# Rescheduling of the two attention layers: head order, stack-load semaphores in two parts, second-pass interleave, row squares and start-up waits

A Trainium2 kernel in raw Bass, reviewed for correctness before it was run.

## The reference

~~~python
import numpy as np
import jax
import jax.numpy as jnp
def _softmax(x, axis=-1):
    return jax.nn.softmax(x, axis=axis)
def _gelu(x):
    return jax.nn.gelu(x, approximate=True)
def _silu(x):
    return jax.nn.silu(x)
def _sigmoid(x):
    return jax.nn.sigmoid(x)
def _layernorm(x, axis=-1, eps=1e-05):
    m = jnp.mean(x, axis=axis, keepdims=True)
    v = jnp.var(x, axis=axis, keepdims=True)
    return (x - m) / jnp.sqrt(v + eps)
def _scatter_add(tgt, idx, src, axis=0):
    return tgt.at[idx].add(src)
def _segment_sum(src, seg, n):
    return jax.ops.segment_sum(src, seg, n)
kernel_name = 'mk_xattn_seq_d2_seqx_r4_04728d'
def setup_inputs(seed: int=0):
    np.random.seed(seed)
    _w = jnp.asarray
    def _rec_inputs():
        import jax
        import jax.numpy as jnp
        _rk = jax.random.key(seed)
        x = -0.0005146 + 1 * jax.random.normal(jax.random.fold_in(_rk, 1), (16, 256, 512), jnp.float32)
        _lenS = 256 - jax.random.randint(jax.random.fold_in(_rk, 7), (16,), 0, max(1, 256 // 4) + 1, jnp.int32)
        _lenS2 = 256 - jax.random.randint(jax.random.fold_in(_rk, 8), (16,), 0, max(1, 256 // 4) + 1, jnp.int32)
        _ctx_2048P = jax.random.normal(jax.random.fold_in(_rk, 11), (16, 16, 512), jnp.float32)
        _ctx_2048c = jax.random.dirichlet(jax.random.fold_in(_rk, 511), 0.3 * jnp.ones((16,), jnp.float32), (16, 256))
        _ctx_2048t = jnp.einsum('bsk,bkd->bsd', _ctx_2048c, _ctx_2048P)
        _ctx_2048t = _ctx_2048t * jax.lax.rsqrt(jnp.mean(jnp.square(_ctx_2048t)) + 1e-12) * 0.953939
        ctx_2048 = -0.000392918 + 0.999932 * (_ctx_2048t + 0.3 * jax.random.normal(jax.random.fold_in(_rk, 611), (16, 256, 512), jnp.float32))
        _validS = jnp.arange(256)[None, :] < _lenS[:, None]
        _validS2 = jnp.arange(256)[None, :] < _lenS2[:, None]
        _causal = jnp.tril(jnp.ones((256, 256), dtype=bool))
        mask_BxS2_ik0 = jnp.where(jnp.broadcast_to(_validS2[:, :], (16, 256)), 0, 1).astype(jnp.int32)
        mask_BxS2_bf1 = jnp.ones((16, 256), dtype=bool)
        return (x, ctx_2048, mask_BxS2_ik0, mask_BxS2_bf1)
    x, ctx_2048, mask_BxS2_ik0, mask_BxS2_bf1 = _rec_inputs()
    def _L0_xattn_setup():
        import jax, jax.numpy as jnp
        import numpy as np
        B, P, K, H, NH = (4, 512, 64, 512, 16)
        DH = H // NH
        EPS = 1e-06
        def rmsnorm(x, w):
            var = jnp.mean(jnp.square(x), axis=-1, keepdims=True)
            return x * jax.lax.rsqrt(var + EPS) * w
        key = jax.random.key(seed)
        ks = jax.random.split(key, 12)
        s = 0.02
        return {'x': jax.random.normal(ks[0], (B, P, H), jnp.float32), 'latents': jax.random.normal(ks[1], (B, K, H), jnp.float32), 'attention_mask': jax.random.randint(ks[2], (B, P), 0, 2, jnp.int32), 'q_w': s * jax.random.normal(ks[3], (H, H), jnp.float32), 'q_b': jnp.zeros((H,), jnp.float32), 'kv_w': s * jax.random.normal(ks[4], (H, 2 * H), jnp.float32), 'kv_b': jnp.zeros((2 * H,), jnp.float32), 'out_w': s * jax.random.normal(ks[5], (H, H), jnp.float32), 'out_b': jnp.zeros((H,), jnp.float32), 'postnorm_w': jnp.ones((H,), jnp.float32), 'mlp_w1': s * jax.random.normal(ks[6], (H, 4 * H), jnp.float32), 'mlp_b1': jnp.zeros((4 * H,), jnp.float32), 'mlp_w2': s * jax.random.normal(ks[7], (4 * H, H), jnp.float32), 'mlp_b2': jnp.zeros((H,), jnp.float32)}
    _L0_xattn_all = _L0_xattn_setup()
    _L0_xattn_in = {k: v for k, v in _L0_xattn_all.items() if k in ('q_w', 'q_b', 'kv_w', 'kv_b', 'out_w', 'out_b', 'postnorm_w', 'mlp_w1', 'mlp_b1', 'mlp_w2', 'mlp_b2')}
    del _L0_xattn_all
    def _L1_xattn_setup():
        import jax, jax.numpy as jnp
        import numpy as np
        HIDDEN = 512
        HEADS = 16
        HEAD_DIM = HIDDEN // HEADS
        LN_EPS = 1e-05
        GATE_INIT = 0.5
        def _layer_norm(x, gamma, beta):
            mu = jnp.mean(x, axis=-1, keepdims=True)
            var = jnp.mean(jnp.square(x - mu), axis=-1, keepdims=True)
            return (x - mu) * jax.lax.rsqrt(var + LN_EPS) * gamma + beta
        key = jax.random.key(seed)
        ks = jax.random.split(key, 8)
        B, T_TEXT, T_AUDIO = (4, 512, 375)
        s = 0.02
        return {'hidden_states': jax.random.normal(ks[0], (B, T_TEXT, HIDDEN), jnp.float32), 'audio_kv': jax.random.normal(ks[1], (B, T_AUDIO, HIDDEN), jnp.float32), 'audio_attention_mask': jnp.ones((B, T_AUDIO), dtype=bool), 'Wq': jax.random.normal(ks[2], (HIDDEN, HIDDEN), jnp.float32) * s, 'Wk': jax.random.normal(ks[3], (HIDDEN, HIDDEN), jnp.float32) * s, 'Wv': jax.random.normal(ks[4], (HIDDEN, HIDDEN), jnp.float32) * s, 'Wo': jax.random.normal(ks[5], (HIDDEN, HIDDEN), jnp.float32) * s, 'ln_gamma': jnp.ones((HIDDEN,), jnp.float32), 'ln_beta': jnp.zeros((HIDDEN,), jnp.float32), 'gate': jnp.array([GATE_INIT], jnp.float32)}
    _L1_xattn_all = _L1_xattn_setup()
    _L1_xattn_in = {k: v for k, v in _L1_xattn_all.items() if k in ('Wq', 'Wk', 'Wv', 'Wo', 'ln_gamma', 'ln_beta', 'gate')}
    del _L1_xattn_all
    return {'x': x, 'ctx_2048': ctx_2048, 'mask_BxS2_ik0': mask_BxS2_ik0, 'mask_BxS2_bf1': mask_BxS2_bf1, 'L0_xattn_q_w': _L0_xattn_in['q_w'], 'L0_xattn_q_b': _L0_xattn_in['q_b'], 'L0_xattn_kv_w': _L0_xattn_in['kv_w'], 'L0_xattn_kv_b': _L0_xattn_in['kv_b'], 'L0_xattn_out_w': _L0_xattn_in['out_w'], 'L0_xattn_out_b': _L0_xattn_in['out_b'], 'L0_xattn_postnorm_w': _L0_xattn_in['postnorm_w'], 'L0_xattn_mlp_w1': _L0_xattn_in['mlp_w1'], 'L0_xattn_mlp_b1': _L0_xattn_in['mlp_b1'], 'L0_xattn_mlp_w2': _L0_xattn_in['mlp_w2'], 'L0_xattn_mlp_b2': _L0_xattn_in['mlp_b2'], 'L1_xattn_Wq': _L1_xattn_in['Wq'], 'L1_xattn_Wk': _L1_xattn_in['Wk'], 'L1_xattn_Wv': _L1_xattn_in['Wv'], 'L1_xattn_Wo': _L1_xattn_in['Wo'], 'L1_xattn_ln_gamma': _L1_xattn_in['ln_gamma'], 'L1_xattn_ln_beta': _L1_xattn_in['ln_beta'], 'L1_xattn_gate': _L1_xattn_in['gate']}
def reference(x, ctx_2048, mask_BxS2_ik0, mask_BxS2_bf1, L0_xattn_q_w, L0_xattn_q_b, L0_xattn_kv_w, L0_xattn_kv_b, L0_xattn_out_w, L0_xattn_out_b, L0_xattn_postnorm_w, L0_xattn_mlp_w1, L0_xattn_mlp_b1, L0_xattn_mlp_w2, L0_xattn_mlp_b2, L1_xattn_Wq, L1_xattn_Wk, L1_xattn_Wv, L1_xattn_Wo, L1_xattn_ln_gamma, L1_xattn_ln_beta, L1_xattn_gate):
    import jax
    import jax.numpy as jnp
    def _L0_xattn_ref(x, latents, attention_mask, q_w, q_b, kv_w, kv_b, out_w, out_b, postnorm_w, mlp_w1, mlp_b1, mlp_w2, mlp_b2):
        import jax, jax.numpy as jnp
        import numpy as np
        B, P, K, H, NH = (4, 512, 64, 512, 16)
        DH = H // NH
        EPS = 1e-06
        def rmsnorm(x, w):
            var = jnp.mean(jnp.square(x), axis=-1, keepdims=True)
            return x * jax.lax.rsqrt(var + EPS) * w
        b, p, _ = x.shape
        k_len = latents.shape[1]
        residual = latents
        h = jnp.concatenate([x, latents], axis=1)
        q = (latents @ q_w + q_b).reshape(b, k_len, NH, DH)
        kv = (h @ kv_w + kv_b).reshape(b, p + k_len, NH, DH, 2)
        kmat, v = (kv[..., 0], kv[..., 1])
        attn = jnp.einsum('bkhd,bnhd->bhkn', q, kmat) / DH
        full_mask = jnp.concatenate([attention_mask.astype(bool), jnp.ones((b, k_len), bool)], axis=-1)
        attn = jnp.where(full_mask[:, None, None, :], attn, -jnp.inf)
        attn = jax.nn.softmax(attn.astype(jnp.float32), axis=-1).astype(q.dtype)
        attn_out = jnp.einsum('bhkn,bnhd->bkhd', attn, v).reshape(b, k_len, H)
        attn_out = attn_out @ out_w + out_b + residual
        out = rmsnorm(attn_out, postnorm_w)
        out = jax.nn.gelu(out @ mlp_w1 + mlp_b1) @ mlp_w2 + mlp_b2
        return out + residual
    def _L1_xattn_ref(hidden_states, audio_kv, audio_attention_mask, Wq, Wk, Wv, Wo, ln_gamma, ln_beta, gate):
        import jax, jax.numpy as jnp
        import numpy as np
        HIDDEN = 512
        HEADS = 16
        HEAD_DIM = HIDDEN // HEADS
        LN_EPS = 1e-05
        GATE_INIT = 0.5
        def _layer_norm(x, gamma, beta):
            mu = jnp.mean(x, axis=-1, keepdims=True)
            var = jnp.mean(jnp.square(x - mu), axis=-1, keepdims=True)
            return (x - mu) * jax.lax.rsqrt(var + LN_EPS) * gamma + beta
        B, Tt, D = hidden_states.shape
        Ta = audio_kv.shape[1]
        scale = HEAD_DIM ** (-0.5)
        a = _layer_norm(audio_kv, ln_gamma, ln_beta)
        Q = (hidden_states @ Wq.T).reshape(B, Tt, HEADS, HEAD_DIM).transpose(0, 2, 1, 3)
        K = (a @ Wk.T).reshape(B, Ta, HEADS, HEAD_DIM).transpose(0, 2, 1, 3)
        V = (a @ Wv.T).reshape(B, Ta, HEADS, HEAD_DIM).transpose(0, 2, 1, 3)
        scores = jnp.einsum('bhtd,bhsd->bhts', Q, K) * scale
        mask = audio_attention_mask[:, None, None, :]
        scores = jnp.where(mask, scores, jnp.float32(-jnp.inf))
        attn = jax.nn.softmax(scores, axis=-1)
        out = jnp.einsum('bhts,bhsd->bhtd', attn, V)
        out = out.transpose(0, 2, 1, 3).reshape(B, Tt, D)
        out = out @ Wo.T
        return hidden_states + jnp.tanh(gate) * out
    x = _L0_xattn_ref(ctx_2048, x, mask_BxS2_ik0, L0_xattn_q_w, L0_xattn_q_b, L0_xattn_kv_w, L0_xattn_kv_b, L0_xattn_out_w, L0_xattn_out_b, L0_xattn_postnorm_w, L0_xattn_mlp_w1, L0_xattn_mlp_b1, L0_xattn_mlp_w2, L0_xattn_mlp_b2)
    x = _L1_xattn_ref(x, ctx_2048, mask_BxS2_bf1, L1_xattn_Wq, L1_xattn_Wk, L1_xattn_Wv, L1_xattn_Wo, L1_xattn_ln_gamma, L1_xattn_ln_beta, L1_xattn_gate)
    return x
_drawn_inputs = setup_inputs
def setup_inputs(seed=0):
    import zlib
    import numpy as np
    out = dict(_drawn_inputs(seed))
    spreads = {'L0_xattn_q_b': (0.0, 0.8),
     'L0_xattn_kv_b': (0.0, 0.763),
     'L0_xattn_out_b': (0.0, 1.152),
     'L0_xattn_postnorm_w': (1.0, 0.2),
     'L0_xattn_mlp_b1': (0.0, 0.1),
     'L0_xattn_mlp_b2': (0.0, 0.1),
     'L1_xattn_ln_gamma': (1.0, 0.6),
     'L1_xattn_ln_beta': (0.0, 0.8)}
    factors = {'L0_xattn_q_w': 8.0,
     'L0_xattn_kv_w': 8.0,
     'L0_xattn_out_w': 5.05,
     'L1_xattn_Wq': 8.0,
     'L1_xattn_Wk': 8.0}
    for name, (base, spread) in spreads.items():
        noise = np.random.default_rng([zlib.crc32(name.encode()), seed]).standard_normal(out[name].shape)
        drawn = base * np.exp(spread * noise) if base else spread * noise
        out[name] = jnp.asarray(drawn.astype(out[name].dtype))
    for name, factor in factors.items():
        out[name] = (out[name] * factor).astype(out[name].dtype)
    return out
~~~

## The kernel before

This version passed the check below.

Parts that the change does not touch are left out, as marked.

~~~python
import concourse.bass as bass
from concourse import mybir
import itertools
from contextlib import ExitStack
F32 = mybir.dt.float32
F32R = mybir.dt.float32r
ALU = mybir.AluOpType
ACT = mybir.ActivationFunctionType
AXIS_X = mybir.AxisListType.X
P = 128
B = 16
S = 256
D = 512
FB = D // P
HEADS = 16
DH = D // HEADS
HG = P // DH
QT = S // P
HIDDEN = 4 * D
MB = HIDDEN // P
SPLIT = 3
MASK_ROW = SPLIT * DH
SHIFT_ROW = MASK_ROW + 1
LN_EXP_SET = "natural_log_exp_and_others"
ROWS_MAX = SHIFT_ROW
ROWS_ALL = SHIFT_ROW + 2
MASKED = -1.0e30
RMS_EPS = 1e-6
LN_EPS = 1e-5
CHUNK = 512
def at_least(eng, sem, value):
    if not (isinstance(value, int) and value <= 0):
        eng.wait_ge(sem, value)
def f32(ap):
    return ap.bitcast(F32)
def product(pe, out, left, right, start, stop):
    (left_h, left_l), (right_h, right_l) = left, right
    pe.matmul(out, left_l, right_h, start=start, stop=False)
# ... lines 39 to 45 left out
UNITS = [(1, 0), (1, 1), (2, 0), (1, 2), (2, 1), (1, 3), (2, 2), (2, 3)]
UPS_AHEAD = 3
# ... lines 48 to 50 left out
class MlpParts:
# ... lines 52 to 62 left out
    def w1_low(self, dve, u, part):
        dve.wait_ge(self.given["w_high"], FB * u + part + 1)
        dve.scalar_tensor_tensor(self.w1_part(u, part, 1), unit_stage(self.room, u)[:, part, :],
                                 self.norm_w_col[:, part:part + 1], f32(self.w1_part(u, part, 0)),
                                 ALU.mult, ALU.subtract).then_inc(self.given["w_low"], 1)
    def first_w1_high(self, pool, u, part):
        pool.wait_ge(self.given[f"raw_loaded{u % 2}"], 16)
# ... lines 70 to 82 left out
    def up(self, pe, c, m):
        for f in range(FB):
            if isinstance(c, int) and c == 0 and m % FB == 0:
                pe.wait_ge(self.given["w_low"], FB * UNITS.index((1, m // FB)) + f + 1)
            if m == 0:
                pe.wait_ge(self.given["norm_low"], FB * c + f + 1)
# ... lines 89 to 91 left out
class Layer1Parts:
    BANK = [0, 1, 2, 0, 1, 2, 3, 0]
# ... lines 94 to 130 left out
    def token_low(self, dve, k):
        dve.wait_ge(self.given["high_done"], k + 1)
        dve.tensor_tensor(self.feats[1][:, k, :], self.turn_ps[:, k, :], f32(self.feats[0][:, k, :]), ALU.subtract
                          ).then_inc(self.given["low_done"], 1)
    def weight_part(self, n, which):
        return self.arena[which][:, n % FB, D * (n // FB):D * (n // FB + 1)]
# ... lines 137 to 147 left out
    def weight_low(self, dve, n):
        dve.wait_ge(self.given["w_high"], n + 1)
        dve.scalar_tensor_tensor(self.weight_part(n, 1), self.turn_ps[:, self.BANK[n], :],
                                 LAYER1_SCALE if n < FB else 1.0, f32(self.weight_part(n, 0)),
                                 ALU.mult, ALU.subtract).then_inc(self.given["w_low"], 1)
def attention_layer(nc, layer, query_src, key_src, mask_src, weights, vectors, residual_src,
                    mask_rows, result, room, given, norm_room, ident, arena, feats, banks, vec=None,
                    source_stored=None, load_ahead=None, ahead=None, spare=None):
    first = layer == 0
    KEYS = 2 * S if first else S
    KB = KEYS // P
    KEY_COL = 0 if first else S
    SCALE = 1.0 / DH if first else LAYER1_SCALE
    STEPS = HEADS * (QT if first else 1)
    RING = 4
    PROBS = 5
    PSTEPS = FB * KB
    NT, NK, NQ = (0 if first else FB), FB, (FB // 2 if first else 0)
    ITEMS = NT + NK + NQ
    HALF = HEADS // 2
    HALVES = 2
    GROUPS = FB // HALVES
    WIDTH = S + KEYS
    Q_COLS, K_COLS = slice(0, S), slice(S, WIDTH)
    Q_HIGH, K_LOW = slice(0, S), slice(S, WIDTH)
    Q_LOW, K_HIGH = slice(WIDTH, WIDTH + S), slice(WIDTH + S, 2 * WIDTH)
    STACK_DMAS = HG * 4 + 1
    SHIFT_ROWS = 2 * HALF
    KIND = ([("tokens", f) for f in range(NT)]
            + ([("key", 0), ("key", 1), ("query", 0), ("key", 2), ("key", 3), ("query", 1)] if first
               else [("both", g) for g in range(NK)]))
    assert len(KIND) == ITEMS
    PLAIN_V = KB - 2
    MIXED = 5 if first else NT + NK - 1
    SLOT = [("share", 0)] + ([("v", 0), ("v", 1), ("late", 2), ("late", 3)] if first else [])
    SLOT += [("item", k) for k in range(MIXED)]
    SLOTS = len(SLOT)
    RUN = 4
    AHEAD = RING
    STEPS_AT_FIRST = [2, 3, 3, 2, 2, 3, 3, 3, 3, 2] if first else [2, 2, 2, 2, 2, 2, 2, 2]
    STEPS_IN_SLOT = [3, 3, 3, 2, 2, 3, 3, 3, 3, 3] if first else [1, 1, 1, 1, 0, 3, 3, 2]
    AFTER_T = SLOT.index(("item", NT))
    FIRST_AHEAD = AHEAD + 2 if first else 0
    KEYS_SOONER = (0,) if first else ()
    PARTS_AT_FIRST = [[(0,), (1,), (2, 3)], [(0,), (1,), (2, 3)]] if first else [[(0, 1, 2, 3)], [(0, 1, 2, 3)]]
    V_AHEAD = 1 if first else 2
    V_COPIES_IN_SLOT = {2: (0,), 3: (1,), AFTER_T: (2, 3)} if first else {}
    TURN_SLOT = AFTER_T + 1 if first else AFTER_T
    NORM_SLOT = AFTER_T + 3
    VALUE_SLOT = AFTER_T
    SHARE_BEHIND = {} if first else {1: 2, 2: 3}
    assert len(STEPS_IN_SLOT) == SLOTS and AHEAD + sum(STEPS_IN_SLOT) == STEPS
    assert len(STEPS_AT_FIRST) == SLOTS and FIRST_AHEAD + sum(STEPS_AT_FIRST) == STEPS
    if not first:
        x_view = query_src.rearrange("b (t p) d -> b p t d", p=P)
        c_view = key_src.rearrange("b (t p) d -> b p t d", p=P)
    res_view = residual_src.rearrange("b (t p) d -> b p t d", p=P)
    out_view = None if first else result.rearrange("b (t p) d -> b p t d", p=P)
    ctx = ExitStack()
    with ctx:
        def sb(name, shape, dt=F32):
            return ctx.enter_context(nc.sbuf_tensor(f"l{layer}_{name}", shape, dt))
        def sem(name):
            return given[name] if name in given else ctx.enter_context(nc.semaphore(f"l{layer}_{name}"))
# ... lines 212 to 220 left out
        BUFFERS = [1, 1] if first else [2, 1]
# ... lines 222 to 266 left out
        tokens_loaded, part_done = sems_if(not first, "tokens_loaded", "part_done")
        v_shared, v_done, v_copied = sem("v_shared"), sem("v_done"), sem("v_copied")
        block_loaded, split_high_done, split_low_done = sems_if(
            first, "block_loaded", "split_high_done", "split_low_done")
        ln_step, stats_done, ln_rstd_done, ln_scaled, ln_done = sems_if(
            not first, "ln_step", "stats_done", "ln_rstd_done", "ln_scaled", "ln_done")
        stack_loaded = [sem(f"stack_loaded{h}") for h in range(HALVES)]
        first_loaded = [[sem(f"first_loaded{h}_{n}") for n in range(len(PARTS_AT_FIRST[h]))] for h in range(HALVES)]
        scores_done, max_done, shift_made, shift_turned, shift_copied = (
            sem(n) for n in ("scores_done", "max_done", "shift_made", "shift_turned", "shift_copied"))
        shift_loaded = [sem(f"shift_loaded{h}") for h in range(2)]
        sum_done, log_done, shift_step = sem("sum_done"), sem("log_done"), sem("shift_step")
        shifted_done, probs_ready, pv_done = sem("shifted_done"), sem("probs_ready"), sem("pv_done")
# ... lines 280 to 316 left out
        SPLITS = len(split_ops)
        T_ITEMS = [("item", k) for k in range(NT)]
        K_ITEMS = [("item", k) for k in range(NT, ITEMS)]
        if first:
            SPLITS_OF_K, SPLITS_OF_Q, SPLITS_OF_V = 2, 4, 6
            FIRST = [("split", n) for n in range(3)]
            for n in range(4):
                FIRST += [K_ITEMS[n], ("split", n + 3)]
            STEP = [("step", k) for k in range(FIRST_AHEAD)]
            FIRST_OF_DVE = FIRST + STEP[0:1] + K_ITEMS[4:5] + STEP[1:4] + K_ITEMS[5:] + STEP[4:] + [("split", 7)]
            FIRST += [("split", 7)] + K_ITEMS[4:5] + STEP[0:3] + K_ITEMS[5:] + STEP[3:]
        else:
            SPLITS_OF_K = SPLITS_OF_Q = 2 * FB
            SPLITS_OF_V = 3 * FB
            FIRST = FIRST_OF_DVE = K_ITEMS + [("split", n) for n in range(2 * FB, SPLITS)]
# ... lines 332 to 337 left out
        def turn_slot(a):
            return TURN_SLOT
        def norm_banks(b):
            return item_ps if first and isinstance(b, int) and b == B - 2 else o_ps
        SHIFT_MADE_AT, SHIFT_TURNED_AT, SHIFT_COPIED_AT, NORM_TURNED_AT = 19, 21, 20, 25
        V_OF_ACT = [] if first else list(range(KB))
        def head_of(a, k):
            n = k // QT if first else k
            if isinstance(a, int) and a == 0:
                half, i = n // HALF, n % HALF
                return HALF * half + HG * (i % GROUPS) + i // GROUPS
            return n
        def part_of(half, j):
            return [j in part for part in PARTS_AT_FIRST[half]].index(True)
        def part_count(half, n):
            moves = sum(6 if half == 0 and j in KEYS_SOONER else 4 for j in PARTS_AT_FIRST[half][n])
            return 16 * (moves + (n == 0))
        def stack_moved(eng, half, batches):
            if not isinstance(batches, int) or batches > 1:
                eng.wait_ge(stack_loaded[half], 16 * STACK_DMAS * (batches - 1))
            elif batches == 1:
                for n in range(len(PARTS_AT_FIRST[half])):
                    eng.wait_ge(first_loaded[half][n], part_count(half, n))
        def v_bank(t):
            return item_ps[t][:, :] if t < PLAIN_V else o_ps[t - PLAIN_V][:, :]
        def sums_later(slot):
# ... lines 364 to 379 left out
        VECTORS, VECTORS_EARLY = 5, 2
        CONSTS = 2
# ... lines 382 to 384 left out
        def load_tokens(sp, b):
            sp.dma_start(tokens[:, 0:QT, :], x_view[b]).then_inc(tokens_loaded, 16)
            sp.dma_start(tokens[:, QT:2 * QT, :], c_view[b]).then_inc(tokens_loaded, 16)
        def stack_of(parity):
            return [buffers[parity % len(buffers)] for buffers in stacks]
        def moved_of(p, half, j):
            return first_loaded[half][part_of(half, j)] if isinstance(p, int) and p == 0 else stack_loaded[half]
        def move_stack(queue, stack, p, half, j, slots):
            def move(slot, to_cols, src):
                queue.dma_start(f32(stack[half][DH * slot:DH * (slot + 1), j:HALF:HG, to_cols]), f32(src)
                                ).then_inc(moved_of(p, half, j), 16)
            src = qk[DH * j:DH * (j + 1), GROUPS * half:GROUPS * (half + 1), :]
            if "keys" in slots:
# ... lines 398 to 415 left out
        FIRST_OF_ACT = [(), () if first else (HG - 1,)]
# ... lines 417 to 420 left out
        def _(sp):
# ... lines 422 to 434 left out
            def iteration(p, a, prev, parity):
# ... lines 436 to 441 left out
                if not first and p is not None and not (isinstance(p, int) and p in (0, B - 1)):
                    sp.wait_ge(item_done, ITEMS * p + NT)
                    load_tokens(sp, p + 1)
                def load_shift(half):
                    sp.wait_ge(shift_copied, HALVES * a + half + 1)
                    for part in range(2):
                        sp.dma_start(
# ... lines 449 to 451 left out
                def load_stack(half, parts):
                    if 0 in parts:
# ... lines 454 to 459 left out
                        if sooner:
                            sp.wait_ge(low_done, NT + GROUPS)
                            for j in sooner:
                                move_stack(sp, next_stack, p, half, j, ("keys",))
                        sp.wait_ge(low_done, lows_of(p, half))
                        for j in sooner:
                            move_stack(sp, next_stack, p, half, j, ("queries",))
                        parts = [j for j in parts if j not in sooner]
                    for j in parts:
                        if a is not None or j not in FIRST_OF_ACT[half]:
                            move_stack(sp, next_stack, p, half, j, range(SPLIT))
                if p is None and load_ahead is not None:
                    for half in range(HALVES):
                        sp.wait_ge(stack_loaded[half], 16 * STACK_DMAS * (B - 1))
                    sp.wait_ge(stored, 16 * 2)
                    load_ahead(sp)
                if a is not None:
                    load_shift(0)
                    load_rows()
                if first and prev is not None:
                    sp.wait_ge(nT_done, prev + 1)
                    sp.dma_start(result[prev], nT[:, :, :]).then_inc(stored, 16)
                if not first and a is not None and p is not None:
                    load_stack(0, range(0, 1))
# ... lines 484 to 489 left out
                if p is not None:
                    for half in range(HALVES):
                        if a is not None and (first or half):
                            sp.wait_ge(shifted_done, PSTEPS * a + PSTEPS // HALVES * (half + 1))
                        load_stack(half, range(HG) if first or a is None or half else range(1, HG))
                if first and isinstance(p, int) and p == 0:
# ... lines 496 to 513 left out
            if first:
                sp.wait_ge(nT_done, B)
                sp.dma_start(result[B - 1], nT[:, :, :]).then_inc(stored, 16)
            else:
                sp.wait_ge(stored, 16 * B)
        @block.gpsimd
        def _(pool):
# ... lines 521 to 526 left out
            def split_tokens(b, f):
                pool.wait_ge(block_loaded, 16 * b + 16)
                if not isinstance(b, int) or b > 0:
                    if f < FB - 1:
                        pool.wait_ge(v_shared, (FB - 1) * (b - 1) + f + 1)
                    else:
                        pool.wait_ge(v_done, KB * b)
                pool.tensor_tensor(stat[:, :, 5], stat[:, :, 5], eps[:, :], ALU.mult)
                pool.tensor_copy(hT[0][:, f, :], tokens[:, f, :]).then_inc(split_high_done, 1)
# ... lines 536 to 564 left out
            def normalise_rows(b):
# ... lines 566 to 569 left out
                n.then_inc(norm_done, 1)
            def iteration(p, a, prev):
                if first and p is None:
                    row_scale(prev)
# ... lines 574 to 618 left out
        def _(act):
# ... lines 620 to 630 left out
            def high(b, k):
                act.wait_ge(item_done, ITEMS * b + k + 1)
                ps = item_ps[k % 2]
                if k < NT:
                    if not isinstance(b, int) or b > 0:
                        if k < FB - 1:
                            act.wait_ge(v_shared, (FB - 1) * (b - 1) + k + 1)
                        else:
                            act.wait_ge(v_done, KB * b)
                    n = act.activation(hT[0][:, k, :], ps[:, :], ACT.Copy)
                elif KIND[k][0] == "both":
# ... lines 642 to 666 left out
            def copy_shift(a, half):
                act.wait_ge(shift_turned, HALVES * a + half + 1)
                at_least(act, shift_loaded[half], 32 * a)
                act.activation(shiftT[0:SHIFT_ROWS, half, :], o_ps[half][0:SHIFT_ROWS, 0:S], ACT.Copy
                               ).then_inc(shift_copied, 1)
            def exps(a, s):
                act.wait_ge(shifted_done, PSTEPS * a + s + 1)
                if not first and isinstance(a, int) and a == 0 and s == PROBS - 1:
                    act.wait_ge(part_done, 1)
                if s >= PROBS:
                    act.wait_ge(pv_done, PSTEPS * a + s - PROBS + 1)
                act.activation(probs[s % PROBS].rearrange("p (a b) -> p a b", a=2),
                               score_ps[:, 2 * (s % 2):2 * (s % 2) + 2, :], ACT.Exp).then_inc(probs_ready, 1)
            def o_high(a, g):
                act.wait_ge(pv_done, PSTEPS * a + KB * (g + 1))
                if first and isinstance(a, int) and a == 0 and g == 0:
                    act.wait_ge(late_vec_loaded, 16 * (VECTORS - VECTORS_EARLY))
# ... lines 684 to 688 left out
                n.then_inc(o_high_done, 1)
            def square_rows(b):
                act.wait_ge(rows_done, QT * (b + 1))
                at_least(act, stored, 16 * b)
# ... lines 693 to 695 left out
            def copy_v(b, t):
                act.wait_ge(v_done, KB * b + t + 1)
                at_least(act, pv_done, PSTEPS * b)
                act.activation(v[:, t, :], v_bank(t), ACT.Copy).then_inc(v_copied, 1)
# ... lines 700 to 716 left out
                    for k in range(AHEAD):
                        step_sum(p, k)
            def second_pass_of_four_keys(p, a):
                exps(a, 0)
                exps(a, 1)
                exps(a, 2)
                copy_shift(a, 1)
                if p is not None:
                    high(p, MIXED)
                exps(a, 3)
                exps(a, KB)
                for g in range(FB):
                    o_high(a, g)
                    for s in range(KB * (g + 1) + 1, min(KB * (g + 2) + 1, PSTEPS)):
                        exps(a, s)
                if p is not None:
                    for k in range(AHEAD):
                        step_sum(p, k)
            def iteration(p, a, prev):
                if first and prev is not None:
                    square_rows(prev)
                if first and p is None:
                    for k in range(AHEAD, STEPS):
                        step_sum(a, k)
                        if k == SHIFT_COPIED_AT:
                            copy_shift(a, 0)
                    second_pass_of_four_keys(p, a)
                    return
                for slot in range(SLOTS + 1):
                    kind, n = kind_of(slot - 1, p, a)
                    if kind == "item" and n >= NT:
                        high(p, n)
                    if a is not None and slot == VALUE_SLOT:
                        for t in V_OF_ACT:
                            copy_v(a, t)
                    kind, n = kind_of(slot, p, a)
# ... lines 753 to 777 left out
            for kind, n in FIRST:
                if kind == "step":
                    step_sum(0, n)
                elif kind == "split":
                    split_high(n)
                    if not first and n == SPLITS - 1:
                        act.wait_ge(low_done, ITEMS)
                        for j in FIRST_OF_ACT[1]:
                            move_stack(act, stack_of(0), 0, 1, j, range(SPLIT))
# ... lines 787 to 798 left out
        def _(dve):
# ... lines 800 to 804 left out
            def split_low(n):
                _u, src, (high, low), scale = split_ops[n]
                dve.wait_ge(w_high, n + 1)
                dve.scalar_tensor_tensor(low, src, scale, f32(high), ALU.mult, ALU.subtract).then_inc(w_low, 1)
            def vectors_ready():
                if first:
# ... lines 811 to 845 left out
            def low(b, k):
                dve.wait_ge(high_done, ITEMS * b + k + 1)
                ps = item_ps[k % 2]
                if k < NT:
# ... lines 850 to 858 left out
                else:
                    for i in range(2):
                        g = 2 * KIND[k][1] + i
                        n = dve.scalar_tensor_tensor(qk[:, g, Q_LOW], ps[:, S * i:S * (i + 1)], bq[:, g:g + 1],
                                                     f32(qk[:, g, Q_HIGH]), ALU.add, ALU.subtract)
                n.then_inc(low_done, 1)
            def step_max(a, k):
                dve.wait_ge(scores_done, STEPS * a + k + 1)
# ... lines 867 to 873 left out
            def make_shift(a, half):
                dve.wait_ge(log_done, HALVES * a + half + 1)
                heads, log = slice(HALF * half, HALF * (half + 1)), log_sum[:, half, :, :]
                high = shift[:, half, :, 0:HALF]
                dve.tensor_tensor(log, neg_max[:, :, heads], log, ALU.subtract).then_inc(shift_step, 1)
                dve.wait_ge(shift_step, 2 * (HALVES * a + half) + 1)
                dve.tensor_copy(high.bitcast(F32R), log).then_inc(shift_step, 1)
                dve.wait_ge(shift_step, 2 * (HALVES * a + half) + 2)
                dve.tensor_tensor(shift[:, half, :, HALF:2 * HALF].bitcast(F32R), log, high, ALU.subtract
                                  ).then_inc(shift_made, 1)
            def o_low(a, g):
# ... lines 885 to 888 left out
                else:
                    n = dve.tensor_tensor(oT[1][:, g, :], o_ps[g % 2][:, 0:S], f32(oT[0][:, g, :]), ALU.subtract)
                n.then_inc(o_low_done, 1)
            def finish(a):
                dve.wait_ge(out_done, a + 1)
# ... lines 894 to 1004 left out
        def _(pe):
            pe.wait_ge(ident_made, 2)
            def turn_weights(n):
                u, ps, _parts, _scale = split_ops[n]
                pe.wait_ge(raw_sem[u], raw_count[u])
                if n >= RING:
                    pe.wait_ge(w_low, n - RING + 1)
                for o in range(FB):
                    m = pe.transpose(ps[:, P * o:P * (o + 1)], raw_view(u)[:, o, P * (n % FB):P * (n % FB + 1)],
                                     ident[:, :])
                m.then_inc(w_turned, 1)
            def keep_running(count):
                for _n in range(count):
                    pe.transpose(score_ps[:, 0, 0:P], ident[:, :], ident[:, :])
            def values_copied(batches):
                pe.wait_ge(v_copied, KB * batches)
            def item(b, a, k, step=None):
                def bank_free():
                    if k < 2 and a is not None:
                        if not isinstance(a, int) or a > 0:
                            pe.wait_ge(rows_done, QT * a - QT + k + 1)
                        if PLAIN_V:
                            pe.wait_ge(v_copied, KB * a + k + 1)
                ps = item_ps[k % 2]
                if k < NT:
# ... lines 1030 to 1052 left out
            def tokens_split(b, f):
                if first:
                    pe.wait_ge(split_low_done, FB * b + f + 1)
                else:
                    pe.wait_ge(low_done, ITEMS * b + f + 1)
            def outputs_of(k):
                kind, g = KIND[k]
# ... lines 1060 to 1070 left out
            def first_keys():
                for c in range(2):
                    pe.wait_ge(w_low, SPLITS_OF_K - 1 + c)
                    for k in (NT, NT + 1):
                        for f in (2 * c, 2 * c + 1):
# ... lines 1076 to 1080 left out
            def first_query():
                pe.wait_ge(low_done, NT + 1)
                for i in range(2):
                    for f in range(FB):
                        if i == 0 and f % 2 == 0:
                            pe.wait_ge(w_low, SPLITS_OF_Q - 1 + f // 2)
                        n = item_product(NT + 2, i, f)
                n.then_inc(item_done, 1)
# ... lines 1089 to 1092 left out
            def v_item(b, t, step):
                at_least(pe, rows_done, QT * (b - 1) + t + 1)
                pe.wait_ge(low_done, ITEMS * (b + 1) - 1 + t)
                for f in range(FB):
                    step()
                    n = v_passes(b, t, f)
                    if t == 1 and f < 2:
                        n.then_inc(v_shared, 1)
                n.then_inc(v_done, 1)
            def v_ahead(b):
                pe.wait_ge(low_done, ITEMS * (b + 1))
                at_least(pe, o_low_done, FB * b - 1)
                for f in range(V_AHEAD):
                    v_passes(b, PLAIN_V, f)
            def v_share(b, f):
                at_first = isinstance(b, int) and b == 0
                if f == 0:
# ... lines 1110 to 1118 left out
            def scores(stack, a, k):
                if k < RING:
                    at_least(pe, probs_ready, PSTEPS * a)
                    if not first and isinstance(a, int) and a == 0:
                        pe.wait_ge(w_low, SPLITS)
                else:
                    pe.wait_ge(sum_done, STEPS * a + k - RING + 1)
                h = head_of(a, k)
                half = h // HALF
                if isinstance(a, int) and a == 0:
                    n = part_of(half, h % HG)
                    pe.wait_ge(first_loaded[half][n], part_count(half, n))
                elif h % HALF == 0:
                    pe.wait_ge(stack_loaded[half], 16 * STACK_DMAS * a)
                for q in ([k % QT] if first else range(QT)):
                    out = score_ps[:, k % RING, :] if first else score_ps[:, k % RING, S * q:S * (q + 1)]
                    rows = stack[h // HALF][0:ROWS_MAX, h % HALF, :]
                    m = pe.matmul(out, rows[:, P * q:P * (q + 1)], rows[:, K_COLS],
                                  start=True, stop=True)
                m.then_inc(scores_done, 1)
            def turn_shift(a, half):
                pe.wait_ge(shift_made, HALVES * a + half + 1)
                values_copied(a + 1)
                if first and half == 1 and norm_banks(a - 1) is o_ps:
# ... lines 1143 to 1147 left out
                n.then_inc(shift_turned, 1)
            def shifted(stack, a, s):
                g, kb = s // KB, s % KB
                if s % (2 * KB) == 0:
                    pe.wait_ge(shift_loaded[s // (2 * KB)], 32 * (a + 1))
                if s < 2:
                    pe.wait_ge(sum_done, STEPS * (a + 1) - 2 + 2 * s)
                else:
                    pe.wait_ge(probs_ready, PSTEPS * a + s - 1)
                for j in range(HG):
                    h = HG * g + j
# ... lines 1159 to 1163 left out
            def weigh(a, s):
                g, kb = s // KB, s % KB
                pe.wait_ge(probs_ready, PSTEPS * a + s + 1)
                if kb == 0 and g < 2:
                    pe.wait_ge(shift_copied, HALVES * a + g + 1)
                if kb == 0 and g >= 2:
                    pe.wait_ge(o_low_done, FB * a + g - 1)
                for j in range(HG):
                    h, to = HG * g + j, slice(DH * j, DH * (j + 1))
                    n = pe.matmul(o_ps[g % 2][to, 0:S], v[:, kb, DH * h:DH * (h + 1)],
                                  probs[s % PROBS][:, S * j:S * (j + 1)], start=(kb == 0), stop=(kb == KB - 1),
                                  skip_group_check=True, tile_position=(0, DH * j))
                n.then_inc(pv_done, 1)
            def project(a, g):
                if isinstance(a, int) and a == 0 and g == 0:
                    pe.wait_ge(w_low, SPLITS)
                if norm_banks(a - 1) is item_ps and g == 0:
                    pe.wait_ge(nT_done, a)
                pe.wait_ge(o_low_done, FB * a + g + 1)
                for t in range(QT):
                    n = product(pe, item_ps[t][:, :], [o[:, g, P * t:P * (t + 1)] for o in oT],
                                [w[:, g, :] for w in wo], g == 0, g == FB - 1)
                if g == FB - 1:
                    n.then_inc(out_done, 1)
            def turn_norm(a, last=False):
                pe.wait_ge(norm_done, a + 1)
                if norm_banks(a) is item_ps:
                    pe.wait_ge(v_copied, KB * (a + 1) + 2)
                elif not last:
                    values_copied(a + 2)
                    pe.wait_ge(shift_copied, HALVES * (a + 1) + 1)
                for f in range(FB):
                    for t in range(QT):
# ... lines 1197 to 1199 left out
            def items_free(p):
                if p is not None:
                    pe.wait_ge(low_done, ITEMS * (p + 1))
            def second_pass_of_two_keys(p, a, run, shifted, next_scores):
                run(0)
                shifted(a, 4)
# ... lines 1206 to 1212 left out
                if p is not None:
                    v_ahead(p)
                    for k in range(AHEAD):
                        next_scores(p, k)
                project(a, 2)
            def groups_of_four_keys(p, a, run, shifted):
                shifted(a, KB)
                run(0)
                for g in range(1, FB):
                    shifted(a, KB * g + 1)
                    shifted(a, KB * g + 2)
                    if g == 1:
                        items_free(p)
                    project(a, g - 1)
                    shifted(a, KB * g + 3)
                    if g < FB - 1:
                        shifted(a, KB * g + 4)
                    run(g)
            def last_batch_of_four_keys(a, stack, run, shifted):
                pieces = iter([(t, f) for t in range(KB) for f in range(V_AHEAD if t == PLAIN_V else 0, FB)])
                def next_of_v():
                    t, f = next(pieces)
                    if f == 0 and t > PLAIN_V:
                        pe.wait_ge(o_low_done, FB * a)
                    elif f == 0 and t < PLAIN_V:
                        pe.wait_ge(rows_done, QT * (a - 1) + t + 1)
# ... lines 1239 to 1255 left out
                project(a, 3)
            def second_pass_of_four_keys(p, a, run, shifted, next_scores):
                groups_of_four_keys(p, a, run, shifted)
                for k in range(AHEAD):
                    next_scores(p, k)
                v_ahead(p)
            def iteration(p, a, prev, parity):
                stack, next_stack = stack_of(parity + 1), stack_of(parity)
                def my_shifted(a, s):
# ... lines 1265 to 1313 left out
                    second_pass_of_four_keys(p, a, run, my_shifted, next_scores)
                else:
                    second_pass_of_two_keys(p, a, run, my_shifted, next_scores)
                project(a, 3)
            ahead_steps = iter(range(FIRST_AHEAD))
            if first:
                keep_running(36)
            for kind, n in FIRST:
                if kind == "item":
                    if n == NT and not first:
                        pe.wait_ge(w_low, SPLITS_OF_Q)
                    if n == NT and first:
                        first_keys()
                        first_query()
                    elif first and n == ITEMS - 1:
                        item(0, None, n, lambda: scores(stack_of(0), 0, next(ahead_steps)))
                        pe.wait_ge(w_low, SPLITS_OF_V)
                        v_ahead(0)
                        for k in ahead_steps:
# ... lines 1333 to 1335 left out
                elif kind == "split" and not first:
                    turn_weights(n)
            pe.wait_ge(w_low, SPLITS_OF_V)
            iteration(1, 0, None, 1)
            if first:
# ... lines 1341 to 1357 left out
class MlpBeginning:
# ... lines 1359 to 1369 left out
    def load_later(self, sp):
        sp.wait_ge(self.parts.given["w_low"], FB)
        self.load_unit(sp, 2)
    def load_vectors(self, sp):
# ... lines 1374 to 1384 left out
    def first_lows(self, dve):
        for f in range(FB):
            self.parts.w1_low(dve, 0, f)
        for f in range(FB):
            self.parts.norm_low(dve, 0, f)
def layer1_first_loads(room, given, x, context, wq, wk, wv, wo):
    def load_weights(sp):
        for n, w in ((0, wq), (1, wk)):
# ... lines 1393 to 1407 left out
def mlp(nc, nT, x, x1, begun, banks, rows, given, nT_stored, loads_ahead, ahead, ln_vectors):
    CHUNKS = B * S // CHUNK
    PAIR = CHUNK // S
    TT = CHUNK // P
    LAG = 2
    LAG_AT_FIRST = 5
    HBUF = 3
    LAST = CHUNKS - 1
# ... lines 1416 to 1422 left out
    with ctx:
        def sb(name, shape, dt=F32):
            return ctx.enter_context(nc.sbuf_tensor(f"mlp_{name}", shape, dt))
        def sem(name):
            return given[name] if name in given else ctx.enter_context(nc.semaphore(f"mlp_{name}"))
# ... lines 1428 to 1444 left out
        QUARTER = MB // FB
        def w2_part(u, part, which):
            return w2_sb[which][:, FB * UNITS[u][1] + part, :]
        UNIT_BEHIND = {1: 2, 3: 3, 5: 4, 7: 5, 9: 6, 11: 7}
# ... lines 1449 to 1666 left out
def build(nc, t, out):
    nT = nc.dram_tensor("norm_transposed", [B, P, FB, S], F32).ap()
    x1 = nc.dram_tensor("layer0_result", [B, S, D], F32).ap()
    mask_rows0 = nc.dram_tensor("mask_rows0", [B, 2 * S], F32).ap()
    mask_rows1 = nc.dram_tensor("mask_rows1", [B, S], F32).ap()
    with ExitStack() as ctx:
        def sem(name):
            return ctx.enter_context(nc.semaphore(name))
        room = ctx.enter_context(nc.sbuf_tensor("room", [P, 3, FB * CHUNK], F32))
        norm_room = ctx.enter_context(nc.sbuf_tensor("norm_room", [P, FB * S], F32))
        ident = ctx.enter_context(nc.sbuf_tensor("ident", [P, P], F32))
        norm_w = ctx.enter_context(nc.sbuf_tensor("norm_w", [P, FB], F32))
        arena = [ctx.enter_context(nc.sbuf_tensor(f"weights_{p}", [P, FB, HIDDEN], F32R)) for p in "hl"]
        feats = [ctx.enter_context(nc.sbuf_tensor(f"feats_{p}", [P, FB, CHUNK], F32R)) for p in "hl"]
        banks = ([ctx.enter_context(nc.psum_tensor(f"item_ps{n}", [P, D], F32)) for n in range(2)],
                 ctx.enter_context(nc.psum_tensor("score_ps", [P, 4, 512], F32)),
                 [ctx.enter_context(nc.psum_tensor(f"o_ps{n}", [P, D], F32)) for n in range(2)])
# ... lines 1684 to 1692 left out
        b1_col = ctx.enter_context(nc.sbuf_tensor("b1_col", [P, MB], F32))
        b2_row = ctx.enter_context(nc.sbuf_tensor("b2_row", [P, D], F32))
# ... lines 1695 to 1704 left out
        rows = ctx.enter_context(nc.sbuf_tensor("rows", [P, CHUNK // P, D], F32))
        vec = {name: ctx.enter_context(nc.sbuf_tensor(f"ln_{name}", shape, F32)) for name, shape in (
# ... lines 1707 to 1723 left out
INPUTS = ["x", "ctx_2048", "mask_BxS2_ik0", "mask_BxS2_bf1", "L0_xattn_q_w", "L0_xattn_q_b", "L0_xattn_kv_w",
# ... lines 1725 to 1727 left out
def kernel(**inputs):
# ... lines 1729 to 1733 left out
    for name in INPUTS:
# ... lines 1735 to 1738 left out
        tensors[name] = nc.dram_tensor(f"in_{name}", a.shape, mybir.dt.from_np(a.dtype), kind="ExternalInput").ap()
    turned = np.stack([inputs["x"], inputs["ctx_2048"]], axis=1).reshape(B, 2 * S, FB, P).transpose(0, 3, 2, 1)
    arrays["in_features"] = np.ascontiguousarray(turned)
    tensors["features"] = nc.dram_tensor("in_features", turned.shape, F32, kind="ExternalInput").ap()
    out = nc.dram_tensor("out", [B, S, D], F32, kind="ExternalOutput").ap()
# ... lines 1744 to 1747 left out
~~~

## The change

The change tightens the attention schedule. Every batch now uses the head order that only batch 0 used, so each half's stack can be awaited in two parts and scoring can begin when heads 0, 4, 1 and 5 have landed. In the four-key second pass the output projection is split per row tile and placed between the shifted score products, with the exponentials reordered to match. The row squares move to a later slot, one step moves between slots, the first early value product drops a wait, and the tensor engine is kept warm longer at the start.

~~~diff
--- before.py
+++ after.py
@@ -170,9 +170,10 @@
     WIDTH = S + KEYS
     Q_COLS, K_COLS = slice(0, S), slice(S, WIDTH)
     Q_HIGH, K_LOW = slice(0, S), slice(S, WIDTH)
     Q_LOW, K_HIGH = slice(WIDTH, WIDTH + S), slice(WIDTH + S, 2 * WIDTH)
-    STACK_DMAS = HG * 4 + 1
+    STACK_PARTS = [(0, 1), (2, 3)]
+    PART_DMAS = [2 * 4 + 1, 2 * 4]
     SHIFT_ROWS = 2 * HALF
     KIND = ([("tokens", f) for f in range(NT)]
             + ([("key", 0), ("key", 1), ("query", 0), ("key", 2), ("key", 3), ("query", 1)] if first
                else [("both", g) for g in range(NK)]))
@@ -184,9 +185,9 @@
     SLOTS = len(SLOT)
     RUN = 4
     AHEAD = RING
     STEPS_AT_FIRST = [2, 3, 3, 2, 2, 3, 3, 3, 3, 2] if first else [2, 2, 2, 2, 2, 2, 2, 2]
-    STEPS_IN_SLOT = [3, 3, 3, 2, 2, 3, 3, 3, 3, 3] if first else [1, 1, 1, 1, 0, 3, 3, 2]
+    STEPS_IN_SLOT = [3, 3, 3, 2, 2, 4, 3, 3, 3, 2] if first else [1, 1, 1, 1, 0, 3, 3, 2]
     AFTER_T = SLOT.index(("item", NT))
     FIRST_AHEAD = AHEAD + 2 if first else 0
     KEYS_SOONER = (0,) if first else ()
     PARTS_AT_FIRST = [[(0,), (1,), (2, 3)], [(0,), (1,), (2, 3)]] if first else [[(0, 1, 2, 3)], [(0, 1, 2, 3)]]
@@ -194,8 +195,9 @@
     V_COPIES_IN_SLOT = {2: (0,), 3: (1,), AFTER_T: (2, 3)} if first else {}
     TURN_SLOT = AFTER_T + 1 if first else AFTER_T
     NORM_SLOT = AFTER_T + 3
     VALUE_SLOT = AFTER_T
+    SQUARE_SLOT = 2
     SHARE_BEHIND = {} if first else {1: 2, 2: 3}
     assert len(STEPS_IN_SLOT) == SLOTS and AHEAD + sum(STEPS_IN_SLOT) == STEPS
     assert len(STEPS_AT_FIRST) == SLOTS and FIRST_AHEAD + sum(STEPS_AT_FIRST) == STEPS
     if not first:
@@ -269,9 +271,9 @@
         block_loaded, split_high_done, split_low_done = sems_if(
             first, "block_loaded", "split_high_done", "split_low_done")
         ln_step, stats_done, ln_rstd_done, ln_scaled, ln_done = sems_if(
             not first, "ln_step", "stats_done", "ln_rstd_done", "ln_scaled", "ln_done")
-        stack_loaded = [sem(f"stack_loaded{h}") for h in range(HALVES)]
+        stack_loaded = [[sem(f"stack_loaded{h}_{n}") for n in range(len(STACK_PARTS))] for h in range(HALVES)]
         first_loaded = [[sem(f"first_loaded{h}_{n}") for n in range(len(PARTS_AT_FIRST[h]))] for h in range(HALVES)]
         scores_done, max_done, shift_made, shift_turned, shift_copied = (
             sem(n) for n in ("scores_done", "max_done", "shift_made", "shift_turned", "shift_copied"))
         shift_loaded = [sem(f"shift_loaded{h}") for h in range(2)]
@@ -342,20 +344,19 @@
         SHIFT_MADE_AT, SHIFT_TURNED_AT, SHIFT_COPIED_AT, NORM_TURNED_AT = 19, 21, 20, 25
         V_OF_ACT = [] if first else list(range(KB))
         def head_of(a, k):
             n = k // QT if first else k
-            if isinstance(a, int) and a == 0:
-                half, i = n // HALF, n % HALF
-                return HALF * half + HG * (i % GROUPS) + i // GROUPS
-            return n
+            half, i = n // HALF, n % HALF
+            return HALF * half + HG * (i % GROUPS) + i // GROUPS
         def part_of(half, j):
             return [j in part for part in PARTS_AT_FIRST[half]].index(True)
         def part_count(half, n):
             moves = sum(6 if half == 0 and j in KEYS_SOONER else 4 for j in PARTS_AT_FIRST[half][n])
             return 16 * (moves + (n == 0))
         def stack_moved(eng, half, batches):
             if not isinstance(batches, int) or batches > 1:
-                eng.wait_ge(stack_loaded[half], 16 * STACK_DMAS * (batches - 1))
+                for n in range(len(STACK_PARTS)):
+                    eng.wait_ge(stack_loaded[half][n], 16 * PART_DMAS[n] * (batches - 1))
             elif batches == 1:
                 for n in range(len(PARTS_AT_FIRST[half])):
                     eng.wait_ge(first_loaded[half][n], part_count(half, n))
         def v_bank(t):
@@ -387,9 +388,11 @@
             sp.dma_start(tokens[:, QT:2 * QT, :], c_view[b]).then_inc(tokens_loaded, 16)
         def stack_of(parity):
             return [buffers[parity % len(buffers)] for buffers in stacks]
         def moved_of(p, half, j):
-            return first_loaded[half][part_of(half, j)] if isinstance(p, int) and p == 0 else stack_loaded[half]
+            if isinstance(p, int) and p == 0:
+                return first_loaded[half][part_of(half, j)]
+            return stack_loaded[half][j // 2]
         def move_stack(queue, stack, p, half, j, slots):
             def move(slot, to_cols, src):
                 queue.dma_start(f32(stack[half][DH * slot:DH * (slot + 1), j:HALF:HG, to_cols]), f32(src)
                                 ).then_inc(moved_of(p, half, j), 16)
@@ -469,9 +472,10 @@
                         if a is not None or j not in FIRST_OF_ACT[half]:
                             move_stack(sp, next_stack, p, half, j, range(SPLIT))
                 if p is None and load_ahead is not None:
                     for half in range(HALVES):
-                        sp.wait_ge(stack_loaded[half], 16 * STACK_DMAS * (B - 1))
+                        for n in range(len(STACK_PARTS)):
+                            sp.wait_ge(stack_loaded[half][n], 16 * PART_DMAS[n] * (B - 1))
                     sp.wait_ge(stored, 16 * 2)
                     load_ahead(sp)
                 if a is not None:
                     load_shift(0)
@@ -719,31 +723,32 @@
             def second_pass_of_four_keys(p, a):
                 exps(a, 0)
                 exps(a, 1)
                 exps(a, 2)
+                exps(a, 3)
                 copy_shift(a, 1)
                 if p is not None:
                     high(p, MIXED)
-                exps(a, 3)
-                exps(a, KB)
-                for g in range(FB):
+                for g in range(FB - 1):
                     o_high(a, g)
-                    for s in range(KB * (g + 1) + 1, min(KB * (g + 2) + 1, PSTEPS)):
+                    for s in range(KB * (g + 1), KB * (g + 2)):
                         exps(a, s)
+                o_high(a, FB - 1)
                 if p is not None:
                     for k in range(AHEAD):
                         step_sum(p, k)
             def iteration(p, a, prev):
-                if first and prev is not None:
+                if first and p is None:
                     square_rows(prev)
-                if first and p is None:
                     for k in range(AHEAD, STEPS):
                         step_sum(a, k)
                         if k == SHIFT_COPIED_AT:
                             copy_shift(a, 0)
                     second_pass_of_four_keys(p, a)
                     return
                 for slot in range(SLOTS + 1):
+                    if first and prev is not None and slot == SQUARE_SLOT:
+                        square_rows(prev)
                     kind, n = kind_of(slot - 1, p, a)
                     if kind == "item" and n >= NT:
                         high(p, n)
                     if a is not None and slot == VALUE_SLOT:
@@ -1099,9 +1104,10 @@
                     if t == 1 and f < 2:
                         n.then_inc(v_shared, 1)
                 n.then_inc(v_done, 1)
             def v_ahead(b):
-                pe.wait_ge(low_done, ITEMS * (b + 1))
+                if not isinstance(b, int) or b > 0 or not first:
+                    pe.wait_ge(low_done, ITEMS * (b + 1))
                 at_least(pe, o_low_done, FB * b - 1)
                 for f in range(V_AHEAD):
                     v_passes(b, PLAIN_V, f)
             def v_share(b, f):
@@ -1127,10 +1133,10 @@
                 half = h // HALF
                 if isinstance(a, int) and a == 0:
                     n = part_of(half, h % HG)
                     pe.wait_ge(first_loaded[half][n], part_count(half, n))
-                elif h % HALF == 0:
-                    pe.wait_ge(stack_loaded[half], 16 * STACK_DMAS * a)
+                elif h % HALF in (0, 2):
+                    pe.wait_ge(stack_loaded[half][h % HALF // 2], 16 * PART_DMAS[h % HALF // 2] * a)
                 for q in ([k % QT] if first else range(QT)):
                     out = score_ps[:, k % RING, :] if first else score_ps[:, k % RING, S * q:S * (q + 1)]
                     rows = stack[h // HALF][0:ROWS_MAX, h % HALF, :]
                     m = pe.matmul(out, rows[:, P * q:P * (q + 1)], rows[:, K_COLS],
@@ -1173,19 +1179,22 @@
                     n = pe.matmul(o_ps[g % 2][to, 0:S], v[:, kb, DH * h:DH * (h + 1)],
                                   probs[s % PROBS][:, S * j:S * (j + 1)], start=(kb == 0), stop=(kb == KB - 1),
                                   skip_group_check=True, tile_position=(0, DH * j))
                 n.then_inc(pv_done, 1)
+            def project_tile(a, g, t):
+                if t == 0:
+                    if isinstance(a, int) and a == 0 and g == 0:
+                        pe.wait_ge(w_low, SPLITS)
+                    if norm_banks(a - 1) is item_ps and g == 0:
+                        pe.wait_ge(nT_done, a)
+                    pe.wait_ge(o_low_done, FB * a + g + 1)
+                n = product(pe, item_ps[t][:, :], [o[:, g, P * t:P * (t + 1)] for o in oT],
+                            [w[:, g, :] for w in wo], g == 0, g == FB - 1)
+                if g == FB - 1 and t == QT - 1:
+                    n.then_inc(out_done, 1)
             def project(a, g):
-                if isinstance(a, int) and a == 0 and g == 0:
-                    pe.wait_ge(w_low, SPLITS)
-                if norm_banks(a - 1) is item_ps and g == 0:
-                    pe.wait_ge(nT_done, a)
-                pe.wait_ge(o_low_done, FB * a + g + 1)
                 for t in range(QT):
-                    n = product(pe, item_ps[t][:, :], [o[:, g, P * t:P * (t + 1)] for o in oT],
-                                [w[:, g, :] for w in wo], g == 0, g == FB - 1)
-                if g == FB - 1:
-                    n.then_inc(out_done, 1)
+                    project_tile(a, g, t)
             def turn_norm(a, last=False):
                 pe.wait_ge(norm_done, a + 1)
                 if norm_banks(a) is item_ps:
                     pe.wait_ge(v_copied, KB * (a + 1) + 2)
@@ -1215,19 +1224,18 @@
                     for k in range(AHEAD):
                         next_scores(p, k)
                 project(a, 2)
             def groups_of_four_keys(p, a, run, shifted):
-                shifted(a, KB)
                 run(0)
                 for g in range(1, FB):
+                    shifted(a, KB * g)
                     shifted(a, KB * g + 1)
-                    shifted(a, KB * g + 2)
                     if g == 1:
                         items_free(p)
-                    project(a, g - 1)
+                    project_tile(a, g - 1, 0)
+                    shifted(a, KB * g + 2)
+                    project_tile(a, g - 1, 1)
                     shifted(a, KB * g + 3)
-                    if g < FB - 1:
-                        shifted(a, KB * g + 4)
                     run(g)
             def last_batch_of_four_keys(a, stack, run, shifted):
                 pieces = iter([(t, f) for t in range(KB) for f in range(V_AHEAD if t == PLAIN_V else 0, FB)])
                 def next_of_v():
@@ -1316,9 +1324,9 @@
                     second_pass_of_two_keys(p, a, run, my_shifted, next_scores)
                 project(a, 3)
             ahead_steps = iter(range(FIRST_AHEAD))
             if first:
-                keep_running(36)
+                keep_running(52)
             for kind, n in FIRST:
                 if kind == "item":
                     if n == NT and not first:
                         pe.wait_ge(w_low, SPLITS_OF_Q)
~~~

## The check

The check is the build for the chip, then a run in the instruction-level simulator with its race detector on. The run must end, and the outputs must be finite and agree with the reference within bounds. The ways it can end:

A. it passes
B. a data race: two accesses to the same memory (SBUF, PSUM or DRAM) that nothing orders, a PSUM bank conflict among them
C. a semaphore race: a wait that different increments can meet, or an increment or clear that is not ordered with a wait and can change what the wait sees
D. deadlock or hang: instructions wait on each other for ever, whether the build finds the cycle, the simulator stops, or the run times out
E. NaN or inf turns up in an output or on the way
F. wrong values: finite, but they differ from the reference by more than the check allows
G. a read of memory that was never written or still holds another tile's data, or an access out of bounds
H. the build refuses the kernel: no space, an operand or instruction that the hardware rules do not allow, or a check of the builder such as low-precision accumulation
I. the chip stops the program with an error

## The review, before the run

**Stack semaphores.** `head_of` gives 0,4,1,5,2,6,3,7 within a half. `move_stack` fills `j:HALF:HG`, so j=0,1 cover heads 0,4,1,5 and j=2,3 cover 2,6,3,7. The waits at `h % HALF in (0, 2)` therefore precede the first head of each part.
- Counts: part 0 gets 2·4 moves plus one more, part 1 gets 2·4, matching `PART_DMAS = [9, 8]` and the old 17. The extra DMA lies in unseen lines. `part_count` already charges it to part 0, so it must go through `moved_of(p, half, 0)`.
- `stack_moved` and the `load_ahead` wait now cover both parts.

**Can the next batch's increments meet an older wait?**
- Layer 0 reloads half 0 only after `shifted_done` reaches 8 for the batch, and half 1 after 16. The part waits at k=0, 8, 16 and 24 come earlier on PE.
- Layer 1 half 0 is double-buffered. Its part 1 wait is at k=4, in slot 0. The next loads need `low_done` from key items in slot 5 and later. Ordered.

**Second pass, layer 0.** `shifted(s)` needs exp s-2. `exps(s)` needs shifted s and, from s=5, weigh s-5.
- ACT runs exps 0–3, `copy_shift(a, 1)`, `high`, `o_high(0)`, exps 4–7, `o_high(1)`, and so on.
- PE runs `run(0)` (exps 0–3), shifted 4 (exp 2), shifted 5 (exp 3), `items_free` (after `high`), tile 0 (after `o_high(0)`), shifted 6 (exp 4), tile 1, shifted 7 (exp 5), `run(1)` (exps 4–7 and `copy_shift(a, 1)`).
- exps 5, 6 and 7 need `pv_done` 1, 2 and 3, already given by `run(0)`.
- In round 2, shifted 8 needs exp 6 and the second shift load, which follows `copy_shift(a, 1)`. Shifted 10 needs exp 8, which follows `o_high(1)`, which needs `run(1)`. Round 3 repeats this.
- No cycle. Each of shifted 4–15 and weigh 0–15 is issued once, and every exponential once.
- exps(3) now precedes `copy_shift(a, 1)`. Shifted 3 needs only exp 1, and the shift copy is first needed at weigh 4.

**PSUM.** Shifted 4 reuses banks 0–1 after exp 2. `o_ps[0]` is restarted at g=2 behind `o_low_done`. `project_tile` keeps all three waits at t=0, and t=1 follows on the same engine. `out_done` still rises once, on the last tile. The open sums in the two `item_ps` banks do not share a bank with the score products.

**`square_rows` at slot 2.** Slots 0 and 1 of ACT need only scores and maxima up to k=9. Pool's splits for the next batch feed items from slot 5 onward, so a `row_scale` waiting for the squares cannot starve slots 0–1. The squares still precede `copy_shift(a, 0)`. They lose their old implied order before `split_tokens`, which touches `stat[:, :, 5]`. That should be a column of its own, but the lines where the squares are written are left out. The `p is None` path keeps the squares first, so every batch is squared once.

**Step counts.** 4+28=32, as asserted. Four steps in slot 5 make k=20 wait for sum 16, which belongs to slot 4, ahead of `high(p, 0)`. Whether `item` offers four step places or drains the rest is unseen.

**`v_ahead(0)` without `low_done`.** It writes `o_ps[0]`, which no batch 0 item uses. It reads layer 0 tokens already awaited through `tokens_split`, and weights behind `SPLITS_OF_V`. `v_item` has its own `low_done` waits for the item banks. Layer 1 keeps the wait.

**Others.** Sixteen more warm-up transposes go to `score_ps` bank 0 on the same engine, ahead of any score. Two more semaphores per layer look affordable. Arithmetic, shapes and dtypes are unchanged.

**Least trust:** the loosened order around the squares in slot 2, then unseen uses of the old semaphore list.

A 85%, B 5%, C 2%, D 4%, E 0.5%, F 1%, G 0.5%, H 1.5%, I 0.5%
Forecast: A.

## The result

The version passed the check. It also gave the right result on a Trainium2 chip.

## Which parts matter

Each of these was run through the same check:

- the change without its part at lines 1177 to 1320 (from `def project(a, g):`) of the kernel before: passed the check

## Why

The version passed, so nothing ran into a cycle, a race or a wrong value. The printed lines account for most of this.

**Head order and stack parts.** Within a half, `head_of` yields 0, 4, 1, 5, 2, 6, 3, 7. The copies land at `j:HALF:HG`, so j = 0 and 1 bring heads 0, 4, 1, 5, and j = 2 and 3 bring the rest. The wait at `h % HALF in (0, 2)` stands before the first head of each part. `PART_DMAS` is 9 and 8, the old 17 split. Batch 0 already used this order and the halves keep their members, so `make_shift`, which works on whole halves, is unaffected.

The separate semaphores matter. Had one semaphore per half been kept and the first part awaited at 16·9, completions of the second part could have filled the count while the first was still landing. The Trainium skill's "DMA: Bandwidth & Descriptors" gives that rule: an intermediate count does not say which bytes have arrived. Such a variant was not run.

**Second pass of layer 0.** `shifted(s)` waits for `probs_ready` at s-1, so it needs exponential s-2. `exps(s)` waits for product s and, from s = 5, for `pv_done` at s-4.
- PE issues `run(0)`, products 4 and 5, tile 0 of group 0, product 6, tile 1, product 7, then `run(1)`.
- ACT issues exponentials 0–3, `copy_shift(a, 1)`, `high`, `o_high(a, 0)`, then exponentials 4–7.

Tile 0 waits for `o_low_done`, and `o_low` reads what `o_high` writes. By its printed waits, `o_high(a, 0)` needs `pv_done` 4, which `run(0)` gives, and in batch 0 also `late_vec_loaded`. Before tile 0 PE also runs `items_free`, which needs the `low` that follows ACT's `high`. In these batches every printed wait points backwards.

A small slip would close a cycle (not run). Suppose ACT had exponentials 4–7 before `o_high(a, 0)`.
- On ACT, `exps(a, 6)` would then stand before `o_high(a, 0)`. On PE, `project_tile(a, 0, 0)` stands before `shifted(a, 6)`.
- ACT would wait at exponential 6 for product 6. PE would wait at tile 0 for `o_low_done`, which depends on the `o_high` still behind ACT.

**The part left out.** Without the part at lines 1177 to 1320, which holds the tile split, the new PE order and the longer warm-up, the rest passed too. The new ACT order therefore also passes with the old PE order: by the printed waits, product 8 before `run(1)` needs only exponential 6 and the second shift load. The pass does not rest on the PE reordering.

**Projection tiles.** All three waits sit under `if t == 0:`, and tile 1 follows on the same queue. `out_done` rises once, on the last group and tile.

**`v_ahead(0)` in layer 0.** It writes `o_ps[0]`, while the items use `item_ps`. The weights stand behind `pe.wait_ge(w_low, SPLITS_OF_V)`. Layer 1, whose weights are turned through PSUM, keeps the wait.

**Squares and steps.** In layer 0, `square_rows` keeps its own waits, `rows_done` and `stored`, and runs once in each iteration that has a previous batch, on either path. Steps sum to 4 + 28 = 32. With the fourth step in slot 5, k = 20 needs 17 sums, steps 0 to 16, and step 16 lies in slot 4.

**Not settled.** The main slot loops, the body of `run`, the place of products 0–3 on PE, most of `last_batch_of_four_keys`, the one extra stack DMA of each half and the writes of `square_rows` are left out above. The pass shows only that they fit. No run shows whether the change saves time.

## On a chip

The chip run gave the right result, which goes beyond the simulator pass, but nothing shown gives its timing. One chip result does not cover every interleaving of the DMAs. Whether 52 warm-up transposes help is also open: the Trainium skill's "TensorE: Matmul & The Clock Gate" says the activity window is free-running and that transposes do not count as busy in the same way.

## The review in hindsight

The forecast was right. What decided it was the trip-by-trip trace of the second pass, with each exponential, product and projection tile matched to its wait, and the check that heads 0, 4, 1, 5 are exactly what j = 0 and 1 deliver. Its count of 9 + 8 = 17 settled the semaphore question as far as the printed lines go; that the extra DMA goes to part 0 was inferred from `part_count`.

Two places were thinner than they read. "Shifted 3 needs only exp 1" is true of its wait, but moving `exps(a, 3)` ahead of `copy_shift(a, 1)` and `high` also requires that PE issue product 3 without first waiting on either. That position lies in lines left out and was not marked as unseen.

The step move was checked for its sums, and the step places of `item` were marked as unseen, but no action keyed to the step number was looked for. Step 20 is also `SHIFT_COPIED_AT`, so if the main loop ties the copy to the step as the printed `p is None` branch does, `copy_shift(a, 0)` moves from slot 6 into slot 5. That deserved a trace against `SHIFT_TURNED_AT` = 21, now the first step of slot 6.

The place it trusted least, the squares in slot 2, caused no failure in the check.

## What to carry to other kernels

When one load is split so that work can begin on its first part, give each part its own semaphore and check that the consumption order reaches each part only after its wait. While the DMAs that share a semaphore are in flight together, a lower threshold on it does not say which bytes have landed. When two engines are reordered together, list both queues and check that every wait points to something already issued. When a step changes slot, look for other actions keyed to its number.
